# Narrower relative-position table and window loads with flat ends filled on GpSimd, and a reshuffled first gate block in the feed-forward

A Trainium2 kernel in raw Bass, reviewed for correctness before it was run.

## The reference

~~~python
import numpy as np
import jax
import jax.numpy as jnp
def _softmax(x, axis=-1):
    return jax.nn.softmax(x, axis=axis)
def _gelu(x):
    return jax.nn.gelu(x, approximate=True)
def _silu(x):
    return jax.nn.silu(x)
def _sigmoid(x):
    return jax.nn.sigmoid(x)
def _layernorm(x, axis=-1, eps=1e-05):
    m = jnp.mean(x, axis=axis, keepdims=True)
    v = jnp.var(x, axis=axis, keepdims=True)
    return (x - m) / jnp.sqrt(v + eps)
def _scatter_add(tgt, idx, src, axis=0):
    return tgt.at[idx].add(src)
def _segment_sum(src, seg, n):
    return jax.ops.segment_sum(src, seg, n)
kernel_name = 'mk_decoder_postln_d1_seqx_r4_d2bd4b'
def setup_inputs(seed: int=0):
    np.random.seed(seed)
    _w = jnp.asarray
    def _rec_inputs():
        import jax
        import jax.numpy as jnp
        _rk = jax.random.key(seed)
        x = 7.22e-05 + 1 * jax.random.normal(jax.random.fold_in(_rk, 1), (4, 1024, 256), jnp.float32)
        _lenS = 1024 - jax.random.randint(jax.random.fold_in(_rk, 7), (4,), 0, max(1, 1024 // 4) + 1, jnp.int32)
        _lenS2 = 154 - jax.random.randint(jax.random.fold_in(_rk, 8), (4,), 0, max(1, 154 // 4) + 1, jnp.int32)
        _ctx_1024P = jax.random.normal(jax.random.fold_in(_rk, 11), (4, 16, 256), jnp.float32)
        _ctx_1024c = jax.random.dirichlet(jax.random.fold_in(_rk, 511), 0.3 * jnp.ones((16,), jnp.float32), (4, 154))
        _ctx_1024t = jnp.einsum('bsk,bkd->bsd', _ctx_1024c, _ctx_1024P)
        _ctx_1024t = _ctx_1024t * jax.lax.rsqrt(jnp.mean(jnp.square(_ctx_1024t)) + 1e-12) * 0.953939
        ctx_1024 = 4.13588e-05 + 0.999923 * (_ctx_1024t + 0.3 * jax.random.normal(jax.random.fold_in(_rk, 611), (4, 154, 256), jnp.float32))
        return (x, ctx_1024)
    x, ctx_1024 = _rec_inputs()
    def _L0_attn_setup():
        import jax, jax.numpy as jnp
        import numpy as np
        HIDDEN = 256
        NUM_HEADS = 16
        HEAD = HIDDEN // NUM_HEADS
        LEFT = 64
        RIGHT = 8
        NUM_POS = LEFT + RIGHT + 1
        key = jax.random.key(seed)
        ks = jax.random.split(key, 10)
        s = 1.0 / np.sqrt(HIDDEN)
        return {'hidden_states': jax.random.normal(ks[0], (4, 512, HIDDEN), jnp.float32), 'Wq': jax.random.normal(ks[1], (HIDDEN, HIDDEN), jnp.float32) * s, 'bq': jax.random.normal(ks[2], (HIDDEN,), jnp.float32) * 0.01, 'Wk': jax.random.normal(ks[3], (HIDDEN, HIDDEN), jnp.float32) * s, 'bk': jax.random.normal(ks[4], (HIDDEN,), jnp.float32) * 0.01, 'Wv': jax.random.normal(ks[5], (HIDDEN, HIDDEN), jnp.float32) * s, 'bv': jax.random.normal(ks[6], (HIDDEN,), jnp.float32) * 0.01, 'Wo': jax.random.normal(ks[7], (HIDDEN, HIDDEN), jnp.float32) * s, 'bo': jax.random.normal(ks[8], (HIDDEN,), jnp.float32) * 0.01, 'dist_emb': jax.random.normal(ks[9], (NUM_POS, HEAD), jnp.float32)}
    _L0_attn_all = _L0_attn_setup()
    _L0_attn_in = {k: v for k, v in _L0_attn_all.items() if k in ('Wq', 'bq', 'Wk', 'bk', 'Wv', 'bv', 'Wo', 'bo', 'dist_emb')}
    del _L0_attn_all
    def _L0_xattn_setup():
        import jax, jax.numpy as jnp
        import numpy as np
        B, SQ, SK, D = (4, 512, 512, 256)
        key = jax.random.key(seed)
        ks = jax.random.split(key, 8)
        s = 1.0 / np.sqrt(D)
        return {'input_seq': jax.random.normal(ks[0], (B, SQ, D), jnp.float32), 'condition_seq': jax.random.normal(ks[1], (B, SK, D), jnp.float32), 'Wq': jax.random.normal(ks[2], (D, D), jnp.float32) * s, 'bq': jnp.zeros((D,), jnp.float32), 'Wk': jax.random.normal(ks[3], (D, D), jnp.float32) * s, 'bk': jnp.zeros((D,), jnp.float32), 'Wv': jax.random.normal(ks[4], (D, D), jnp.float32) * s, 'bv': jnp.zeros((D,), jnp.float32)}
    _L0_xattn_all = _L0_xattn_setup()
    _L0_xattn_in = {k: v for k, v in _L0_xattn_all.items() if k in ('Wq', 'bq', 'Wk', 'bk', 'Wv', 'bv')}
    del _L0_xattn_all
    def _L0_ffn_setup():
        import jax, jax.numpy as jnp
        import numpy as np
        BLOCK = 32
        W_BITS = 4
        ACT_BITS = 16
        def act_qdq(x):
            qmax = 2.0 ** (ACT_BITS - 1) - 1.0
            scale = jnp.maximum(jnp.max(jnp.abs(x)) / qmax, 1e-12)
            return jnp.clip(jnp.round(x / scale), -qmax - 1.0, qmax) * scale
        def fixed_qdq_u16(x):
            scale = 1.0 / 65536.0
            return jnp.clip(jnp.round(x / scale), 0.0, 65535.0) * scale
        def lpbq_dequant(w):
            O, I = w.shape
            qmax = 2.0 ** (W_BITS - 1) - 1.0
            wb = w.reshape(O, I // BLOCK, BLOCK)
            s = jnp.maximum(jnp.max(jnp.abs(wb), axis=-1, keepdims=True) / qmax, 1e-12)
            wq = jnp.clip(jnp.round(wb / s), -qmax - 1.0, qmax) * s
            return wq.reshape(O, I)
        key = jax.random.key(seed)
        k1, k2, k3, k4 = jax.random.split(key, 4)
        B, S, H, I = (2, 1024, 256, 768)
        x = jax.random.normal(k1, (B, S, H), jnp.float32)
        w_gate = jax.random.normal(k2, (I, H), jnp.float32) * 0.02
        w_up = jax.random.normal(k3, (I, H), jnp.float32) * 0.02
        w_down = jax.random.normal(k4, (H, I), jnp.float32) * 0.02
        return {'x': x, 'w_gate': w_gate, 'w_up': w_up, 'w_down': w_down}
    _L0_ffn_all = _L0_ffn_setup()
    _L0_ffn_in = {k: v for k, v in _L0_ffn_all.items() if k in ('w_gate', 'w_up', 'w_down')}
    del _L0_ffn_all
    return {'x': x, 'ctx_1024': ctx_1024, 'L0_attn_Wq': _L0_attn_in['Wq'], 'L0_attn_bq': _L0_attn_in['bq'], 'L0_attn_Wk': _L0_attn_in['Wk'], 'L0_attn_bk': _L0_attn_in['bk'], 'L0_attn_Wv': _L0_attn_in['Wv'], 'L0_attn_bv': _L0_attn_in['bv'], 'L0_attn_Wo': _L0_attn_in['Wo'], 'L0_attn_bo': _L0_attn_in['bo'], 'L0_attn_dist_emb': _L0_attn_in['dist_emb'], 'L0_xattn_Wq': _L0_xattn_in['Wq'], 'L0_xattn_bq': _L0_xattn_in['bq'], 'L0_xattn_Wk': _L0_xattn_in['Wk'], 'L0_xattn_bk': _L0_xattn_in['bk'], 'L0_xattn_Wv': _L0_xattn_in['Wv'], 'L0_xattn_bv': _L0_xattn_in['bv'], 'L0_ffn_w_gate': _L0_ffn_in['w_gate'], 'L0_ffn_w_up': _L0_ffn_in['w_up'], 'L0_ffn_w_down': _L0_ffn_in['w_down']}
def reference(x, ctx_1024, L0_attn_Wq, L0_attn_bq, L0_attn_Wk, L0_attn_bk, L0_attn_Wv, L0_attn_bv, L0_attn_Wo, L0_attn_bo, L0_attn_dist_emb, L0_xattn_Wq, L0_xattn_bq, L0_xattn_Wk, L0_xattn_bk, L0_xattn_Wv, L0_xattn_bv, L0_ffn_w_gate, L0_ffn_w_up, L0_ffn_w_down):
    import jax
    import jax.numpy as jnp
    def _L0_attn_ref(hidden_states, Wq, bq, Wk, bk, Wv, bv, Wo, bo, dist_emb):
        import jax, jax.numpy as jnp
        import numpy as np
        HIDDEN = 256
        NUM_HEADS = 16
        HEAD = HIDDEN // NUM_HEADS
        LEFT = 64
        RIGHT = 8
        NUM_POS = LEFT + RIGHT + 1
        B, L, H = hidden_states.shape
        scale = 1.0 / np.sqrt(HEAD)
        def proj(W, b):
            return (hidden_states @ W.T + b).reshape(B, L, NUM_HEADS, HEAD).transpose(0, 2, 1, 3)
        q = proj(Wq, bq)
        k = proj(Wk, bk)
        v = proj(Wv, bv)
        attn = jnp.einsum('bhld,bhrd->bhlr', q, k) * scale
        dist = jnp.arange(L)[None, :] - jnp.arange(L)[:, None]
        dist = jnp.clip(dist, -LEFT, RIGHT) + LEFT
        pos_emb = dist_emb[dist]
        rel = jnp.einsum('bhld,lrd->bhlr', q, pos_emb) * scale
        attn = jax.nn.softmax(attn + rel, axis=-1)
        out = jnp.einsum('bhlr,bhrd->bhld', attn, v)
        out = out.transpose(0, 2, 1, 3).reshape(B, L, H)
        return out @ Wo.T + bo
    def _L0_xattn_ref(input_seq, condition_seq, Wq, bq, Wk, bk, Wv, bv):
        import jax, jax.numpy as jnp
        import numpy as np
        B, SQ, SK, D = (4, 512, 512, 256)
        q = jnp.einsum('bsd,ed->bse', input_seq, Wq) + bq
        k = jnp.einsum('btd,ed->bte', condition_seq, Wk) + bk
        v = jnp.einsum('btd,ed->bte', condition_seq, Wv) + bv
        scores = jnp.einsum('bse,bte->bst', q, k)
        attn = jax.nn.softmax(scores, axis=-1)
        attended = jnp.einsum('bst,bte->bse', attn, v)
        return attended
    def _L0_ffn_ref(x, w_gate, w_up, w_down):
        import jax, jax.numpy as jnp
        import numpy as np
        BLOCK = 32
        W_BITS = 4
        ACT_BITS = 16
        def act_qdq(x):
            qmax = 2.0 ** (ACT_BITS - 1) - 1.0
            scale = jnp.maximum(jnp.max(jnp.abs(x)) / qmax, 1e-12)
            return jnp.clip(jnp.round(x / scale), -qmax - 1.0, qmax) * scale
        def fixed_qdq_u16(x):
            scale = 1.0 / 65536.0
            return jnp.clip(jnp.round(x / scale), 0.0, 65535.0) * scale
        def lpbq_dequant(w):
            O, I = w.shape
            qmax = 2.0 ** (W_BITS - 1) - 1.0
            wb = w.reshape(O, I // BLOCK, BLOCK)
            s = jnp.maximum(jnp.max(jnp.abs(wb), axis=-1, keepdims=True) / qmax, 1e-12)
            wq = jnp.clip(jnp.round(wb / s), -qmax - 1.0, qmax) * s
            return wq.reshape(O, I)
        x = act_qdq(x)
        up = act_qdq(x @ lpbq_dequant(w_up).T)
        gate = act_qdq(x @ lpbq_dequant(w_gate).T)
        sig = fixed_qdq_u16(jax.nn.sigmoid(gate))
        gate = act_qdq(gate * sig)
        o = act_qdq(gate * up)
        return o @ lpbq_dequant(w_down).T
    x = _layernorm(x + _L0_attn_ref(x, L0_attn_Wq, L0_attn_bq, L0_attn_Wk, L0_attn_bk, L0_attn_Wv, L0_attn_bv, L0_attn_Wo, L0_attn_bo, L0_attn_dist_emb), axis=-1)
    x = _layernorm(x + _L0_xattn_ref(x, ctx_1024, L0_xattn_Wq, L0_xattn_bq, L0_xattn_Wk, L0_xattn_bk, L0_xattn_Wv, L0_xattn_bv), axis=-1)
    x = _layernorm(x + _L0_ffn_ref(x, L0_ffn_w_gate, L0_ffn_w_up, L0_ffn_w_down), axis=-1)
    return x
_drawn_inputs = setup_inputs
def setup_inputs(seed=0):
    import zlib
    import numpy as np
    out = dict(_drawn_inputs(seed))
    spreads = {'L0_xattn_bq': (0.0, 0.1), 'L0_xattn_bk': (0.0, 0.8), 'L0_xattn_bv': (0.0, 0.1)}
    factors = {'L0_attn_bq': 8.0, 'L0_attn_bk': 8.0, 'L0_attn_bo': 2.683}
    for name, (base, spread) in spreads.items():
        noise = np.random.default_rng([zlib.crc32(name.encode()), seed]).standard_normal(out[name].shape)
        drawn = base * np.exp(spread * noise) if base else spread * noise
        out[name] = jnp.asarray(drawn.astype(out[name].dtype))
    for name, factor in factors.items():
        out[name] = (out[name] * factor).astype(out[name].dtype)
    return out
~~~

## The kernel before

This version passed the check below.

Parts that the change does not touch are left out, as marked.

~~~python
import concourse.bass as bass
from concourse import mybir
from contextlib import ExitStack
F32 = mybir.dt.float32
F32R = mybir.dt.float32r
BF16 = mybir.dt.bfloat16
I16 = mybir.dt.int16
U16T = mybir.dt.uint16
ALU = mybir.AluOpType
ACT = mybir.ActivationFunctionType
AX = mybir.AxisListType
P = 128
B, L, D = 4, 1024, 256
N = B * L
NH, HD = 16, 16
LEFT, RIGHT = 64, 8
NJ = LEFT + RIGHT
G = 4
NIT = B * NH // G
HALF = 512
TL = L // P
PADL = P
TW = PADL + NJ + P
WIN = LEFT + P + RIGHT
ZL = LEFT
STEPS = 32
KR = 6 * HD
NP_BUF = 4
LC = 154
FI = 768
FT = FI // P
NBLK = N // HALF
NSC = 5
EPS = 1e-5
QMAX = 32767.0
U16 = 65536.0
TINY = 1e-12
MAGIC = 1.5 * 2.0 ** 23
RMAX = bass.bass_isa.ReduceOp.max
NR = 4
def self_attention(nc, sem, ad, xT, wqT, wkT, wvT, bq, bk, bv, emb, part_of_row, e_lo, e_hi, ident,
                   w_up, w_gate, w_down, wdq, idf, shared, ahead):
    NT = 2 * NIT
    QS = 3
    NW = 3
    NPR = 3
    NB = 3
    LEAD = 8
    CH = 16
    WRAP = RIGHT
    LP = 184
    NC = LP + NJ
    TWID = NC + P
    WID = 2 * P
    VW = HD + 1
    NEG = -3.0e38
    BLKS = 2 * B
    ROW_AT = {0: 0, 1: 1, 3: 2, 4: 3}
    OUT_AT, SHIFT_AT = 2, 5
    SIDE = LEFT + WRAP
    ctx = ExitStack()
    with ctx:
        def sb(name, shape, dt=F32):
            return ctx.enter_context(nc.sbuf_tensor(name, shape, dt))
        def dram(name, shape, dt=F32):
            return nc.dram_tensor(name, shape, dt, kind="Internal").ap()
# ... lines 67 to 70 left out
        psT = ctx.enter_context(nc.psum_tensor("scoresT", [P, NB, HALF], F32))
        psO = ctx.enter_context(nc.psum_tensor("attn_out", [P, HALF], F32))
        psX = ctx.enter_context(nc.psum_tensor("scores_for_max", [P, 2, L], F32))
# ... lines 74 to 112 left out
        t_full = sem("t_full")
        t_read = sem("t_read")
        x_full = sem("x_full")
        x_read = sem("x_read")
        pv_done = sem("pv_done")
        o_copied = sem("o_copied")
        o_rec = sem("o_rec")
        r_padded = sem("r_padded")
        w_cut = sem("w_cut")
        m_left = sem("m_left")
        m_top = sem("m_top")
        m_small = sem("m_small")
        m_ready = sem("m_ready")
        an_ready = sem("an_ready")
        s_dve = sem("s_dve")
        w_in = sem("w_in")
        w_deq = sem("w_deq")
        w_out = sem("w_out")
        qT = sb("qT", [P, QS, G, L], BF16)
# ... lines 132 to 144 left out
        with ExitStack() as early:
            def sbe(name, shape, dt=F32):
                return early.enter_context(nc.sbuf_tensor(name, shape, dt))
# ... lines 148 to 168 left out
        NCONST = 3 + 6
        PART_OUT = ((2, 2, 4, 4), (2, 2, 2, 2))
        VAL_OUT = (2, 1)
        order = [("row", T, j) for T in range(3) for j in range(4)] + [("shift", 0, 0)]
        FIRST = len(order)
# ... lines 174 to 198 left out
        SHIFT_STEP = (7, 0)
# ... lines 200 to 209 left out
        def _(sp):
# ... lines 211 to 214 left out
            for dst, src in ((colb[:, 0:2], bq), (colb[:, 2:4], bk)):
                sp.dma_start(dst, src).then_inc(s_bias, 16)
            for dst, src in ((wk, wkT), (wv, wvT)):
                sp.dma_start(dst[:], src.rearrange("(c p) n -> p c n", p=P)).then_inc(s_w, 16)
            load_x(1)
            for dst, src in ((bvt[:], bv), (idf[:], ident), (embr[:], emb)):
                sp.dma_start(dst, src).then_inc(s_const, 16)
            for slot, p in enumerate((0, 1, 0, 1, 0, 2)):
                first = (0, 3, 5)[p] * HD
                sp.dma_start(prow[HD * slot:HD * (slot + 1)], part_of_row[first:first + HD]).then_inc(s_const, 16)
            def store_part(k, n):
                b, hf = k // 2, k % 2
                cols = slice(hf * HALF, (hf + 1) * HALF)
                sp.wait_ge(a_low, 4 * k + n + 1)
                for gg in range(2):
                    dst = (qd, kd)[n // 2][4 * b + 2 * (n % 2) + gg].rearrange("t r h n -> (r h) t n")
                    src = part[gg * G * HD:(gg + 1) * G * HD, hf, n]
                    sp.dma_start(dst[:, :, cols], src).then_inc(st_part[hf][n], 16)
                    if n >= 2 and hf == 0:
                        sp.dma_start(dst[:, :, L:L + WRAP], src[:, :, 0:WRAP]).then_inc(st_part[hf][n], 16)
            def store_values(k):
                b, hf = k // 2, k % 2
# ... lines 237 to 239 left out
                if hf == 0:
                    sp.dma_start(vd[b, L:L + WRAP], vs[0:WRAP, hf, 0].rearrange("p h r -> p (h r)")).then_inc(st_val[hf], 16)
            def three(t, i, p0, p1, lo, hi):
                return t[i, p0:p1].rearrange("t r h n -> (t r) h n")[:, :, lo:hi]
# ... lines 244 to 249 left out
            def load_k(i):
                k, s = kT[:, i % 2], ld_k[i % 2]
                sp.dma_start(k[0:32], three(kd, i, 0, 2, WRAP, L + WRAP)).then_inc(s, 16)
                sp.dma_start(k[32:64], three(kd, i, 0, 2, WRAP, L + WRAP)).then_inc(s, 16)
                sp.dma_start(k[64:80], three(kd, i, 0, 1, WRAP, L + WRAP)).then_inc(s, 16)
                sp.dma_start(k[80:96], three(kd, i, 2, 3, WRAP, L + WRAP)).then_inc(s, 16)
            def load_max_operands(i):
                q, k, s = qX[:, i % 2], kX[:, i % 2], ld_x[i % 2]
# ... lines 258 to 263 left out
                sp.dma_start(q[112:128], three(qd, i, 1, 2, 0, L)).then_inc(s, 16)
            def load_v(i):
                src = vd[i // 4, WRAP:WRAP + L, G * VW * (i % 4):G * VW * (i % 4 + 1)]
                sp.dma_start(vS[:, i % 2], src.rearrange("(t p) c -> p t c", p=P)).then_inc(ld_v[i % 2], 16)
            def load_windows(T):
                for j in range(4):
                    sp.wait_ge(st_row[j], 16 * (T + 1))
                for h in range(G):
                    first = ((T % 2 * G + h) * HALF) * TWID + P
                    src = bass.AP(tab.tensor, first, [[TWID - 1, P], [P * TWID, 4], [1, WID]])
                    sp.dma_start(win[:, T % NW, :, h, :], src).then_inc(ld_w[T % NW], 16)
            def store_row(T, j):
                sp.wait_ge(r_padded, 4 * T + j + 1)
                if T >= 2:
                    sp.wait_ge(ld_w[(T - 2) % NW], 16 * G * ((T - 2) // NW + 1))
                dst = tab[T % 2].rearrange("h (t p) n -> t p h n", p=P)[j, :, :, 0:NC]
                sp.dma_start(dst, rows[:, j]).then_inc(st_row[j], 16)
            def place_shift(T):
                sp.wait_ge(t_read, entries_to("shift", T, 0))
                for h in range(G):
                    sp.dma_start(qT[96:102, q_slot(T // 2), h, T % 2 * HALF:(T % 2 + 1) * HALF],
                                 sh[6 * h:6 * h + 6, T % 2]).then_inc(sh_in[T % 2], 16)
            def store_attn(T):
                sp.wait_ge(an_ready, T + 1)
                dst = ad[T // 2][T % 2 * HALF:(T % 2 + 1) * HALF, :].rearrange("(t p) n -> p t n", p=P)
                sp.dma_start(dst, an[T % 2]).then_inc(an_out[T % 2], 16)
            sp.wait_ge(s_zero, 1)
            for r in range(2):
                for h in range(G):
                    sp.dma_start(tab[r, h].rearrange("(t p) n -> p t n", p=P)[:, :, NC:TWID],
                                 zero[:, :].rearrange("p (t n) -> p t n", n=P)).then_inc(s_pads, 16)
            def stored(n, k):
                for hf in range(2):
                    sp.wait_ge(st_part[hf][n], 16 * PART_OUT[hf][n] * ((k - hf) // 2 + 1))
            def store_parts(k, *projections):
                for n in projections:
                    store_part(k, n)
            def store_rows(T, *tiles):
                for j in tiles:
                    store_row(T, j)
# ... lines 304 to 311 left out
            load_max_operands(0)
            store_parts(2, 2)
            store_rows(0, 0)
            store_parts(2, 3)
            store_rows(0, 1)
            store_values(2)
            store_parts(3, 0)
            store_rows(0, 2, 3)
            store_parts(3, 1)
            sp.wait_ge(s_pads, 16 * 2 * G)
            load_windows(0)
            load_q(1)
            store_rows(1, 0)
            store_parts(3, 2)
            store_rows(1, 1)
            store_parts(3, 3)
            store_rows(1, 2, 3)
            store_values(3)
            store_parts(4, 0, 1)
# ... lines 331 to 339 left out
            for par in range(2):
                sp.dma_start(kT[99:102, par, :, (TL - 1) * P:L - WRAP], none[0:3, :, 0:P - WRAP]).then_inc(s_wrap, 16)
            for k in range(5, BLKS - 1):
                store_parts(k, 0, 1, 2, 3)
# ... lines 344 to 398 left out
        def _(pool):
# ... lines 400 to 404 left out
            nc.gpsimd.memset(vs[:, :, :, :, HD:VW], 1.0).then_inc(s_ones, 1)
            nc.gpsimd.memset(zero[:], 0.0).then_inc(s_zero, 1)
            link(nc.gpsimd.memset(mcol[:], 0.0))
            def low(k, n):
# ... lines 409 to 411 left out
            def add_value_bias(k, v):
                pool.wait_ge(a_vc, 2 * k + v + 1)
                to = vs[:, k % 2, 2 * v:2 * v + 2, :, 0:HD]
                nc.gpsimd.tensor_tensor(to, to, bvt[:].rearrange("p (h d) -> p h d", d=HD).unsqueeze(1).to_broadcast([P, 2, NH, HD]),
                                        ALU.add).then_inc(a_v, 1)
            def pad_row(T, j):
                pool.wait_ge(t_read, entries_to("row", T, j))
                nc.gpsimd.tensor_copy(rows[:, j, :, 0:LP], rows[:, j, :, LP:LP + 1].to_broadcast([P, G, LP])).then_inc(r_padded, 1)
            def cut_window(T):
                pool.wait_ge(m_top, T + 1)
                cut = win[:, T % NW, 0, :, 0:P - WRAP] if T % 2 == 0 else win[:, T % NW, 3, :, WID - WRAP:WID]
                nc.gpsimd.memset(cut, 0.0).then_inc(w_cut, 1)
            def shift_of(T):
                w = win[:, T % NW, :, :, 0]
                parts = [mcol[:, T % 2, :, 0:6 * G].rearrange("p q (h v t) -> p v q h t", v=2, t=3)[:, :, :, :, t] for t in range(3)]
                both = shift[:].rearrange("p v (q h) -> p v q h", h=G)
                rest = srem[:].rearrange("p v (q h) -> p v q h", h=G)
                pool.wait_ge(ld_w[T % NW], 16 * G * (T // NW + 1))
                link(nc.gpsimd.tensor_scalar(both[:, 1], w, -1.0, None, ALU.mult))
                pool.wait_ge(m_top, T + 1)
                if T >= 2:
                    pool.wait_ge(t_full, entries_to("shift", T - 2, 0))
                link(nc.gpsimd.tensor_copy(parts[0], both))
                link(nc.gpsimd.tensor_tensor(rest, both, parts[0], ALU.subtract))
                link(nc.gpsimd.tensor_copy(parts[1], rest))
                nc.gpsimd.tensor_tensor(parts[2], rest, parts[1], ALU.subtract).then_inc(m_ready, 1)
            def normalise(T):
                pool.wait_ge(o_rec, T + 1)
                if T >= 2:
                    pool.wait_ge(an_out[T % 2], 16 * (T // 2))
                o = ov[:, T % 2].rearrange("p (q h r) -> p q h r", h=G, r=32)
                nc.gpsimd.tensor_tensor(an[T % 2].rearrange("p q (h d) -> p (q h) d", d=HD),
                                        o.rearrange("p q h r -> p (q h) r")[:, :, 0:HD],
                                        orec[:, T % 2].unsqueeze(2).to_broadcast([P, 16, HD]), ALU.mult).then_inc(an_ready, 1)
            for k, n in steps:
                if (k, n) == (0, 4):
                    pool.wait_ge(s_const, 16 * NCONST)
                    pool.wait_ge(s_ones, 1)
                if n < 4:
                    low(k, n)
                else:
                    add_value_bias(k, n - 4)
                if (k, n) in rows_after:
                    pad_row(*rows_after[k, n])
                if (k, n) == (6, 4):
                    shift_of(0)
                    cut_window(0)
            for T in range(NT):
                if T + 3 < NT:
                    pad_row(T + 3, 0)
                    pad_row(T + 3, 1)
                if T:
                    normalise(T - 1)
                if T == NT - 1:
                    pool.wait_ge(m_ready, NT)
                    nc.gpsimd.partition_all_reduce(srem[:, 0, 0:1], srem[:, 1, 0:1], P, RMAX)
                if T + 3 < NT:
                    pad_row(T + 3, 2)
                if T + 1 < NT:
                    shift_of(T + 1)
                    cut_window(T + 1)
                if T + 3 < NT:
                    pad_row(T + 3, 3)
            normalise(NT - 1)
        @block.scalar
        def _(act):
            act.wait_ge(s_prep, 2)
            nc.scalar.activation(spare[:], colc[:, 0:1], ACT.Identity)
            def high(k, n):
                hf = k % 2
                if k >= 2:
                    act.wait_ge(st_part[hf][n], 16 * PART_OUT[hf][n] * (k // 2))
                act.wait_ge(a_full, 6 * k + 1 + n)
                nc.scalar.activation(part[:, hf, n, 0, :], a_bank(n), ACT.Identity, bias=colc[:, n:n + 1]).then_inc(a_high, 1)
            def middle(k, n):
                hf = k % 2
# ... lines 488 to 503 left out
            def copy_row(T, j):
                bank = take("row", T, j)
                if T:
                    act.wait_ge(st_row[j], 16 * T)
                nc.scalar.activation(rows[:, j, :, LP:NC], bank[:, 0:G * NJ].rearrange("p (h n) -> p h n", h=G), ACT.Copy).then_inc(t_read, 1)
            def copy_shift(T):
                bank = take("shift", T, 0)
# ... lines 511 to 560 left out
        def _(dve):
# ... lines 562 to 566 left out
            dve.wait_ge(s_wq, 16)
            nc.vector.tensor_scalar(wq[:], wq[:], 0.25, None, ALU.mult).then_inc(a_wq, 1)
            dve.wait_ge(s_bias, 32)
            nc.vector.tensor_scalar(colc[:, 0:2], colb[:, 0:2], 0.25, None, ALU.mult).then_inc(s_prep, 1)
            nc.vector.tensor_copy(colc[:, 2:4], colb[:, 2:4]).then_inc(s_prep, 1)
            def prepare_embedding():
# ... lines 573 to 582 left out
                link(nc.vector.scalar_tensor_tensor(embS[:], embp[:, 2, :], prow[:, 2:3], embt[:, 0, :], ALU.mult, ALU.add))
                nc.vector.tensor_scalar(nidb[:], idf[:], -1.0, None, ALU.mult).then_inc(s_prep, 1)
            def ones_row(par, h):
                nc.vector.memset(kT[96:102, par, h], 1.0).then_inc(s_bufs, 1)
            def remainder(k, n):
# ... lines 588 to 591 left out
                nc.vector.scalar_tensor_tensor(rem[:, hf, n, :], a_bank(n), colc[:, n:n + 1], part[:, hf, n, 0, :],
                                               ALU.add, ALU.subtract).then_inc(a_rem, 1)
            def chunk(T, c):
                q4, h, n = c // G, c % G, CH * T + c
# ... lines 596 to 599 left out
                if c == 0:
                    dve.wait_ge(ld_w[T % NW], 16 * G * (T // NW + 1))
                    if T >= 2:
                        dve.wait_ge(m_top, T - 1)
# ... lines 604 to 606 left out
                last = nc.vector.tensor_tensor_reduce(junk[:, n % 2, 0:z - a], bank[:, a:z], win[:, T % NW, q4, h, u:u + z - a],
                                                      1.0, NEG, ALU.add, ALU.max, mx[:, T % 2, q4, h, 1:2])
                if a > 0:
                    last = nc.vector.tensor_reduce(mx[:, T % 2, q4, h, 0:1], bank[:, 0:a], AX.X, ALU.max)
                if z < L:
                    last = nc.vector.tensor_reduce(mx[:, T % 2, q4, h, 2:3], bank[:, z:L], AX.X, ALU.max)
                last.then_inc(x_read, 1)
                if c == CH - 1:
                    dve.wait_ge(x_read, n + 1)
                    nc.vector.tensor_tensor(mx[:, T % 2, :, :, 3], mx[:, T % 2, :, :, 0], win[:, T % NW, :, :, 0], ALU.add).then_inc(m_left, 1)
                    if T:
                        dve.wait_ge(m_ready, T)
                    dve.wait_ge(m_left, T + 1)
                    nc.vector.tensor_reduce(shift[:, 0], mx[:, T % 2].rearrange("p q h s -> p (q h) s")[:, :, 1:4], AX.X, ALU.max).then_inc(m_top, 1)
            def reciprocals(T):
                dve.wait_ge(t_read, entries_to("out", T, 0))
                if T >= 2:
                    dve.wait_ge(an_ready, T - 1)
                o = ov[:, T % 2].rearrange("p (g r) -> p g r", r=32)
                nc.vector.reciprocal(orec[:, T % 2], o[:, :, HD]).then_inc(o_rec, 1)
            def dequantise(j):
# ... lines 628 to 633 left out
                link(nc.vector.tensor_scalar(w, w, MAGIC, MAGIC, ALU.add, ALU.subtract))
                nc.vector.tensor_tensor(v, v, ws[:, j].unsqueeze(2).to_broadcast([P, FT * D // 32, 32]), ALU.mult).then_inc(w_deq, 1)
            for k, n in steps:
                if n < 4:
# ... lines 638 to 661 left out
        def _(pe):
# ... lines 663 to 718 left out
                mm(psX[:, n % 2, 0:HALF], qT[0:64, q_slot(i), h, lo:lo + P], kX[0:64, i % 2, h, :], start=True, stop=True)
                mm(psX[:, n % 2, HALF:L], qX[64:128, i % 2, h, lo:lo + P], kX[64:128, i % 2, h, :], start=True,
                   stop=True).then_inc(x_full, 1)
            def scores(T, kt, h):
                i, hf = T // 2, T % 2
                if kt == 0 and h == 0:
                    pe.wait_ge(sh_in[hf], 16 * G * (i + 1))
                    pe.wait_ge(ld_k[i % 2], 16 * 4 * (i // 2 + 1))
                    pe.wait_ge(ld_w[T % NW], 16 * G * (T // NW + 1))
                if kt == TL - 1 and h == 0:
                    pe.wait_ge(w_cut, T + 1)
                bank = bank_for("score", T, G * kt + h)
                k = kT[:, i % 2, h, kt * P:(kt + 1) * P]
                q = qT[:, q_slot(i), h, hf * HALF:(hf + 1) * HALF]
                w = win[:, T % NW, :, h, :]
                side = (kt + 1) % TL - 4 * hf
                if kt == TL - 1 and hf == 1:
                    cut = 0
                elif 0 <= side < 3:
                    cut = side * P + SIDE
                else:
                    cut = min(max((side + 1) * P, 0), HALF)
                near = [(qt - 4 * hf, qt - kt) for qt in (kt, kt + 1) if 4 * hf <= qt < 4 * hf + 4]
                if kt == TL - 1 and hf == 0:
                    near = [(0, 1)]
                pieces = [(a, e, r) for a, e, r in ((0, cut, KR + 3), (cut, HALF, KR + 6)) if a < e]
                for n, (a, e, r) in enumerate(pieces):
                    last = mm(bank[:, a:e], k[0:r], q[0:r, a:e], start=(n == 0), stop=not near and n == len(pieces) - 1,
# ... lines 747 to 841 left out
def decoder_rest(nc, sem, idf, shared, ahead, wdq, out):
    h2d = nc.dram_tensor("second_norm", [NBLK, HALF, D], F32, kind="Internal").ap()
    ud = nc.dram_tensor("up_raw", [NBLK, P, FT * HALF], F32, kind="Internal").ap()
    xd = nc.dram_tensor("x_parts", [NBLK - 2, 2, P, 2 * HALF], F32, kind="Internal").ap()
    with ExitStack() as ctx:
        def sb(name, shape, dt=F32):
            return ctx.enter_context(nc.sbuf_tensor(name, shape, dt))
# ... lines 849 to 867 left out
        ps = ctx.enter_context(nc.psum_tensor("banks", [P, 8, HALF], F32))
# ... lines 869 to 886 left out
        def norm_rstd(pool, i, hf, wait):
            wait(pool, l_aggr, i + 1)
            nc.gpsimd.tensor_scalar(rstd[:, hf, :], mv[:, hf, :, 1], EPS, None, ALU.add).then_inc(l_eps, 1)
            nc.gpsimd.tensor_scalar(shift[:, hf, :], mv[:, hf, :, 0], -1.0, None, ALU.mult).then_inc(l_eps, 1)
            wait(pool, l_eps, 3 * i + 2)
            nc.gpsimd.tensor_tensor(rstd[:, hf, :], rstd[:, hf, :], neg_half[:].to_broadcast([P, 4]), ALU.pow).then_inc(l_eps, 1)
            wait(pool, l_eps, 3 * i + 3)
            nc.gpsimd.tensor_tensor(shift[:, hf, :], shift[:, hf, :], rstd[:, hf, :], ALU.mult).then_inc(l_rstd, 1)
        def norm_rstd_alone(pool, i, hf, wait):
            wait(pool, l_aggr, i + 1)
            k = 3 * 2 * NBLK + i - 2 * NBLK
            nc.gpsimd.tensor_scalar(rstd[:, hf, :], mv[:, hf, :, 1], EPS, None, ALU.add).then_inc(l_eps, 1)
            wait(pool, l_eps, k + 1)
            nc.gpsimd.tensor_tensor(rstd[:, hf, :], rstd[:, hf, :], neg_half[:].to_broadcast([P, 4]), ALU.pow).then_inc(l_rstd, 1)
        def norm_scalar(act, i, hf, h, to, wait):
            wait(act, l_rstd, i + 1)
# ... lines 903 to 912 left out
        def largest_of(dve, k):
            nc.vector.tensor_reduce(top[:, k:k + 1], amax[:, k, :], AX.X, ALU.max).then_inc(t_top, 1)
        def scale_of(dve, k, link, done, coarse=None, source=None):
            dve.wait_ge(t_all, k + 1)
            largest = top_all[:, k:k + 1] if source is None else source
            if coarse is not None:
                dve.wait_ge(link, done)
                nc.vector.tensor_tensor(largest, largest, coarse, ALU.mult).then_inc(link, 1)
                done += 1
                dve.wait_ge(link, done)
            nc.vector.tensor_scalar(step[:, k:k + 1], largest, 1.0 / QMAX, TINY, ALU.mult, ALU.max).then_inc(link, 1)
            done += 1
            dve.wait_ge(link, done)
            if coarse is None:
                nc.vector.reciprocal(inv[:, k:k + 1], step[:, k:k + 1]).then_inc(t_inv, 1)
            else:
                nc.vector.reciprocal(inv[:, k:k + 1], step[:, k:k + 1]).then_inc(link, 1)
                dve.wait_ge(link, done + 1)
                nc.vector.tensor_tensor(inv[:, k:k + 1], inv[:, k:k + 1], coarse, ALU.mult).then_inc(t_inv, 1)
        def scale_pool(pool, k):
            pool.wait_ge(t_top, k + 1)
# ... lines 934 to 938 left out
def cross_attention(nc, sem, ahead, wdq, h2d, idf, wuh, wul, wgh, wgl, wdT, xr, neg_half, magic, s_half, amax, top, top_all, t_top, t_all, ps, l_sum, l_rstd,
                    norm_stats, norm_rstd, norm_scalar, norm_apply, largest_of, scale_of, scale_pool):
    TAIL = LC - P
    ROW = 32
    W_GROUPS = 9
    ctx = ExitStack()
    with ctx:
        def sb(name, shape, dt=F32):
            return ctx.enter_context(nc.sbuf_tensor(name, shape, dt))
# ... lines 948 to 1204 left out
        def _(dve):
            def sum_front(n):
                dve.wait_ge(d_bo, n + 1)
                dve.wait_ge(d_y, n + 1)
                nc.vector.tensor_tensor(h[:, n % 2].rearrange("p q d -> p (q d)"), pair(ps[:, 4:6, :]),
                                        xt[n % 2].rearrange("p q d -> p (q d)"), ALU.add).then_inc(l_sum, 1)
                norm_stats(dve, norm_of[f"front{n}"], n % 2, h[:, n % 2], wait)
            def values(k, to):
                dve.wait_ge(c_v, k + 1)
                rows = slice(0, (P, 2 * ROW)[k])
                nc.vector.tensor_tensor(to[:], pair(ps[rows, 6:8, :]).rearrange("p (b d) -> p b d", d=D),
                                        bvt[rows].unsqueeze(1).to_broadcast([rows.stop, B, D]), ALU.add).then_inc(c_vin, 1)
            def largest_scores(n):
                dve.wait_ge(d_s, n + 1)
# ... lines 1219 to 1275 left out
        def _(pe):
# ... lines 1277 to 1283 left out
            def turn_at(n):
# ... lines 1285 to 1289 left out
                last.then_inc(t_turned, 1)
            def keys(name, weights, src, m):
                to = begin(name)
                for j in range(2):
# ... lines 1294 to 1297 left out
                last.then_inc(t_turned, 1)
            def values(src, rows):
                for b in range(B):
                    for c in range(2):
# ... lines 1302 to 1419 left out
def feed_forward(nc, sem, spare, shared, h2d, ud, xd, wgh, wgl, wuh, wul, wdT, xr, ps, magic, coarse, step, inv, t_inv, amax,
                 largest_of, scale_of, scale_pool, l_sum, norm_stats, norm_rstd, norm_apply, out):
    M_ALL = FT * NBLK
    BANKS = 8
    UP = list(reversed(range(NBLK)))
    KEPT = [NBLK - 2, NBLK - 1]
    ORDER = KEPT + [j for j in range(NBLK) if j not in KEPT]
    THIRDS = [slice(t * 2 * HALF, (t + 1) * 2 * HALF) for t in range(3)]
    WHOLE = [slice(0, FT * HALF)]
    def pieces(k):
        return WHOLE if k else THIRDS
    def handed(k, t):
        return t + 1 if k == 0 else k + len(THIRDS)
    ctx = ExitStack()
    with ctx:
        def sb(name, shape, dt=F32):
            return ctx.enter_context(nc.sbuf_tensor(name, shape, dt))
# ... lines 1437 to 1531 left out
        def _(pool):
            def split_down(j):
                c = slice(j * HALF, (j + 1) * HALF)
                plain = wdT[:].rearrange("p m d -> p (m d)")[:, c]
                pool.wait_ge(f_full, M_ALL)
                nc.gpsimd.tensor_copy(wdh[:, c], plain).then_inc(wd_high, 1)
                pool.wait_ge(wd_high, j + 1)
                nc.gpsimd.tensor_tensor(wdl[:, c], plain, wdh[:, c].bitcast(F32), ALU.subtract).then_inc(wd_low, 1)
            scale_pool(pool, 1)
            pool.wait_ge(f_xg, NBLK)
            for n in range(NBLK):
                if n >= 2:
                    pool.wait_ge(f_g2, handed(n - 2, 2))
                for t, c in enumerate(pieces(n)):
                    pool.wait_ge(f_sig, handed(n, t))
                    nc.gpsimd.tensor_scalar(sig[n % 2][:, c], raw[:, n, c], U16, 1.0, ALU.mult, ALU.mult).then_inc(f_si, 1)
                if 2 <= n < 5:
                    split_down(n - 2)
            scale_pool(pool, 2)
            scale_pool(pool, 3)
            scale_pool(pool, 4)
            for n in range(NBLK + 1):
                norm_rstd(pool, 2 * NBLK + n, n % 2 if n < NBLK else 2, wait)
        @block.scalar
        def _(act):
            def round_rows(n):
                nc.scalar.activation(xi[:, :, n, :], xr[:, :, n, :], ACT.Identity, scale=inv[:, 0:1]).then_inc(f_xi, 1)
            def empty(k, to):
                act.wait_ge(f_full, k + 1)
                nc.scalar.activation(to, ps[:, k % BANKS, :], ACT.Identity, scale=step[:, 0:1]).then_inc(f_out, 1)
            def cols(m):
                return slice(m * HALF, (m + 1) * HALF)
            def round_gate(n):
                if n >= 2:
                    act.wait_ge(f_g2, handed(n - 2, 2))
                for c in pieces(n):
                    nc.scalar.activation(gi[n % 2][:, c], raw[:, n, c], ACT.Identity, scale=inv[:, 1:2]).then_inc(f_gi, 1)
            def sigmoid(n):
                for t, c in enumerate(pieces(n)):
                    act.wait_ge(f_gi, handed(n, t))
                    nc.scalar.activation(raw[:, n, c], gi[n % 2][:, c], ACT.Sigmoid, scale=step[:, 1:2]).then_inc(f_sig, 1)
            def empty_up(j, first, last):
                if first == 0 and j >= 2:
                    act.wait_ge(u_st[j % 2], 16 * (j // 2))
                    act.wait_ge(f_umax, j - 1)
                for m in range(first, last):
                    empty(M_ALL + FT * j + m, ub[j % 2][:, cols(m)])
            def round_up(k):
                j = ORDER[k]
                if k >= 2:
                    act.wait_ge(f_o, handed(k - 2, 2))
                if j not in KEPT:
                    act.wait_ge(u_ld[j % 2], 16 * (j // 2 + 1))
                nc.scalar.activation(ui[k % 2], ub[j % 2], ACT.Identity, scale=inv[:, 2:3]).then_inc(f_ui, 1)
            def round_gated(k):
                if k >= 2:
                    act.wait_ge(f_o, handed(k - 2, 2))
                for c in pieces(k):
                    nc.scalar.activation(gi[k % 2][:, c], raw[:, UP[ORDER[k]], c], ACT.Identity, scale=inv[:, 3:4]).then_inc(f_g2i, 1)
            round_rows(0)
            round_rows(1)
            for n in range(NBLK):
                if n + 2 < NBLK:
                    round_rows(n + 2)
                for m in range(FT):
                    empty(FT * n + m, raw[:, n, cols(m)])
            nc.scalar.activation(spare[:], magic[:, 1:2], ACT.Sigmoid)
            empty_up(0, 0, FT // 2)
            act.wait_ge(t_inv, 2)
            round_gate(0)
            for n in range(NBLK):
                sigmoid(n)
                if n:
                    empty_up(n, 0, FT // 2)
                if n + 1 < NBLK:
                    round_gate(n + 1)
                empty_up(n, FT // 2, FT)
            act.wait_ge(t_inv, 3)
            round_up(0)
            act.wait_ge(t_inv, 4)
            for k in range(NBLK):
                round_gated(k)
                if k < NBLK - 1:
                    round_up(k + 1)
            act.wait_ge(t_inv, 5)
            def round_product(n, c):
                nc.scalar.activation(raw[:, n, c], raw[:, n, c], ACT.Identity, bias=magic[:, 0:1], scale=inv[:, 4:5]).then_inc(o_r, 1)
            def high_part(n, t):
                act.wait_ge(o_r, handed(n, t))
                if n:
                    act.wait_ge(o_read, 3 * (n - 1) + t + 1)
                nc.scalar.activation(oh[t], raw[:, n, THIRDS[t]], ACT.Identity, bias=magic[:, 1:2]).then_inc(o_high, 1)
            for t in range(3):
                round_product(0, THIRDS[t])
# ... lines 1626 to 1634 left out
        def _(dve):
            def split_rows(n):
# ... lines 1637 to 1642 left out
                nc.vector.tensor_tensor(xl[:, n % 2], xi[:, :, n, :], xh[:, n % 2].bitcast(F32), ALU.subtract).then_inc(f_xg, 1)
            def largest(k, n, src, done):
                nc.vector.tensor_reduce(amax[:, k, n:n + 1], src, AX.X, ALU.max, apply_absolute_value=True).then_inc(done, 1)
            def largest_up(j):
                dve.wait_ge(f_out, M_ALL + FT * (j + 1))
# ... lines 1648 to 1657 left out
            dve.wait_ge(f_out, M_ALL)
            largest(1, NBLK, raw[:, NBLK - 1, 4 * HALF:FT * HALF], f_gmax)
            dve.wait_ge(f_gmax, NBLK + 1)
            largest_of(dve, 1)
            scale_of(dve, 1, f_link, 0)
            dve.wait_ge(t_inv, 2)
            nc.vector.tensor_scalar(coarse[:, 0:1], step[:, 1:2], 1.0 / U16, None, ALU.mult).then_inc(f_link, 1)
            for n in range(NBLK):
                for t, c in enumerate(pieces(n)):
                    dve.wait_ge(f_si, handed(n, t))
                    nc.vector.tensor_tensor(raw[:, n, c], gi[n % 2][:, c], sig[n % 2][:, c], ALU.mult).then_inc(f_g2, 1)
                largest_up(n)
                if n == NBLK - 1:
                    dve.wait_ge(f_umax, NBLK)
                    largest_of(dve, 2)
                dve.wait_ge(f_g2, handed(n, 2))
                if n < NBLK - 1:
                    largest(3, n, raw[:, n, :], f_g2max)
            largest(3, NBLK - 1, raw[:, NBLK - 1, 0:4 * HALF], f_g2max)
# ... lines 1677 to 1681 left out
            dve.wait_ge(t_inv, 4)
            nc.vector.tensor_tensor(coarse[:, 1:2], step[:, 2:3], step[:, 3:4], ALU.mult).then_inc(f_link, 1)
            for k in range(NBLK):
                n = UP[ORDER[k]]
                dve.wait_ge(f_ui, k + 1)
                for t, c in enumerate(pieces(k)):
                    dve.wait_ge(f_g2i, handed(k, t))
                    nc.vector.tensor_tensor(raw[:, n, c], gi[k % 2][:, c], ui[k % 2][:, c], ALU.mult).then_inc(f_o, 1)
                dve.wait_ge(f_o, handed(k, 2))
                largest(4, n, raw[:, n, :], f_omax)
            dve.wait_ge(f_omax, NBLK)
# ... lines 1693 to 1699 left out
            def begin(k, n, queries):
# ... lines 1701 to 1708 left out
                y = ps[:, 2 * b:2 * b + 2, :].rearrange("p a (q d) -> p (a q) d", d=D)[:, rows]
                nc.vector.scalar_tensor_tensor(r[:, rows], y, step[:, 4:5], r[:, rows], ALU.mult, ALU.add).then_inc(l_sum, 1)
                norm_stats(dve, 2 * NBLK + k, n % 2 if k < NBLK else 2, r, wait, queries)
            def finish(k, n, queries):
# ... lines 1713 to 1780 left out
def build(nc, xT, wqT, wkT, wvT, bq, bk, bv, emb, part_of_row, e_lo, e_hi, ident,
          x, woT, bo, ctxT, xwq, xwkT, xwvT, xbq, xbk, xbv, w_up, w_gate, w_down, out):
    with ExitStack() as sems:
        def sem(name):
            return sems.enter_context(nc.semaphore(name))
        ad = nc.dram_tensor("attn_all", [NIT, L, G * HD], F32, kind="Internal").ap()
        wdq = nc.dram_tensor("ffn_dequantised", [3, P, FT * D], F32, kind="Internal").ap()
        idf = sems.enter_context(nc.sbuf_tensor("idf", [P, P], F32))
        shared = sems.enter_context(nc.sbuf_tensor("shared", [P, 12 * HALF], F32))
# ... lines 1790 to 1793 left out
def kernel(**inputs):
# ... lines 1795 to 1805 left out
    arrays = {
        "xT": a["x"].reshape(N, D).T, "wqT": by_dim(a["L0_attn_Wq"].T), "wkT": by_dim(a["L0_attn_Wk"].T), "wvT": a["L0_attn_Wv"].T,
        "bq": by_dim(a["L0_attn_bq"]).reshape(2, P).T, "bk": by_dim(a["L0_attn_bk"]).reshape(2, P).T,
        "bv": np.broadcast_to(a["L0_attn_bv"], (P, D)), "emb": np.tile(e.T, (6, 1)), "part_of_row": part_of_row,
        "e_lo": np.tile(np.repeat(e[0], G), 2).reshape(P, 1), "e_hi": np.tile(np.repeat(e[NJ], G), 2).reshape(P, 1),
# ... lines 1811 to 1819 left out
    for name in arrays:
        arrays[name] = np.ascontiguousarray(arrays[name])
        args.append(nc.dram_tensor(name, arrays[name].shape, mybir.dt.from_np(arrays[name].dtype), kind="ExternalInput").ap())
    args.append(nc.dram_tensor("result", [NBLK, HALF, D], F32, kind="ExternalOutput").ap())
# ... lines 1824 to 1827 left out
~~~

## The change

The relative-position table drops 56 columns of left padding. The window loads therefore carry 200 columns instead of 256, and GpSimd fills the constant left end in SBUF for the 72 query rows that need it. The zero pads of the table are stored only as wide as each group of 32 rows is read, and the score matmuls cut every neighbouring tile at `SIDE`, including the fourth. In the feed-forward, the first gate block is quantised third by third with its sigmoid straight behind it. Its scaling to 16 bits moves from GpSimd to VectorE, so the pipeline starts sooner.

~~~diff
--- before.py
+++ after.py
@@ -47,12 +47,14 @@
     NB = 3
     LEAD = 8
     CH = 16
     WRAP = RIGHT
-    LP = 184
+    LP = 128
     NC = LP + NJ
     TWID = NC + P
     WID = 2 * P
+    ENDS = 4
+    FLAT = P - LEFT - WRAP
     VW = HD + 1
     NEG = -3.0e38
     BLKS = 2 * B
     ROW_AT = {0: 0, 1: 1, 3: 2, 4: 3}
@@ -118,8 +120,9 @@
         o_copied = sem("o_copied")
         o_rec = sem("o_rec")
         r_padded = sem("r_padded")
         w_cut = sem("w_cut")
+        w_flat = sem("w_flat")
         m_left = sem("m_left")
         m_top = sem("m_top")
         m_small = sem("m_small")
         m_ready = sem("m_ready")
@@ -269,10 +272,10 @@
                 for j in range(4):
                     sp.wait_ge(st_row[j], 16 * (T + 1))
                 for h in range(G):
                     first = ((T % 2 * G + h) * HALF) * TWID + P
-                    src = bass.AP(tab.tensor, first, [[TWID - 1, P], [P * TWID, 4], [1, WID]])
-                    sp.dma_start(win[:, T % NW, :, h, :], src).then_inc(ld_w[T % NW], 16)
+                    src = bass.AP(tab.tensor, first, [[TWID - 1, P], [P * TWID, 4], [1, WID - FLAT]])
+                    sp.dma_start(win[:, T % NW, :, h, FLAT:WID], src).then_inc(ld_w[T % NW], 16)
             def store_row(T, j):
                 sp.wait_ge(r_padded, 4 * T + j + 1)
                 if T >= 2:
                     sp.wait_ge(ld_w[(T - 2) % NW], 16 * G * ((T - 2) // NW + 1))
@@ -288,11 +291,13 @@
                 dst = ad[T // 2][T % 2 * HALF:(T % 2 + 1) * HALF, :].rearrange("(t p) n -> p t n", p=P)
                 sp.dma_start(dst, an[T % 2]).then_inc(an_out[T % 2], 16)
             sp.wait_ge(s_zero, 1)
             for r in range(2):
-                for h in range(G):
-                    sp.dma_start(tab[r, h].rearrange("(t p) n -> p t n", p=P)[:, :, NC:TWID],
-                                 zero[:, :].rearrange("p (t n) -> p t n", n=P)).then_inc(s_pads, 16)
+                for part_ in range(ENDS):
+                    rows_ = slice(part_ * P // ENDS, (part_ + 1) * P // ENDS)
+                    width = P - rows_.start
+                    dst = tab[r].rearrange("h (t p) n -> p (h t) n", p=P)[rows_, :, NC:NC + width]
+                    sp.dma_start(dst, zero[rows_, 0:width].unsqueeze(1).to_broadcast([P // ENDS, 4 * G, width])).then_inc(s_pads, 16)
             def stored(n, k):
                 for hf in range(2):
                     sp.wait_ge(st_part[hf][n], 16 * PART_OUT[hf][n] * ((k - hf) // 2 + 1))
             def store_parts(k, *projections):
@@ -317,9 +322,9 @@
             store_values(2)
             store_parts(3, 0)
             store_rows(0, 2, 3)
             store_parts(3, 1)
-            sp.wait_ge(s_pads, 16 * 2 * G)
+            sp.wait_ge(s_pads, 16 * 2 * ENDS)
             load_windows(0)
             load_q(1)
             store_rows(1, 0)
             store_parts(3, 2)
@@ -418,12 +423,13 @@
                 pool.wait_ge(t_read, entries_to("row", T, j))
                 nc.gpsimd.tensor_copy(rows[:, j, :, 0:LP], rows[:, j, :, LP:LP + 1].to_broadcast([P, G, LP])).then_inc(r_padded, 1)
             def cut_window(T):
                 pool.wait_ge(m_top, T + 1)
+                pool.wait_ge(w_flat, T + 1)
                 cut = win[:, T % NW, 0, :, 0:P - WRAP] if T % 2 == 0 else win[:, T % NW, 3, :, WID - WRAP:WID]
                 nc.gpsimd.memset(cut, 0.0).then_inc(w_cut, 1)
             def shift_of(T):
-                w = win[:, T % NW, :, :, 0]
+                w = win[:, T % NW, :, :, FLAT]
                 parts = [mcol[:, T % 2, :, 0:6 * G].rearrange("p q (h v t) -> p v q h t", v=2, t=3)[:, :, :, :, t] for t in range(3)]
                 both = shift[:].rearrange("p v (q h) -> p v q h", h=G)
                 rest = srem[:].rearrange("p v (q h) -> p v q h", h=G)
                 pool.wait_ge(ld_w[T % NW], 16 * G * (T // NW + 1))
@@ -434,8 +440,11 @@
                 link(nc.gpsimd.tensor_copy(parts[0], both))
                 link(nc.gpsimd.tensor_tensor(rest, both, parts[0], ALU.subtract))
                 link(nc.gpsimd.tensor_copy(parts[1], rest))
                 nc.gpsimd.tensor_tensor(parts[2], rest, parts[1], ALU.subtract).then_inc(m_ready, 1)
+            def fill_ends(T):
+                ends = win[0:SIDE, T % NW].rearrange("p q h n -> p (q h) n")
+                nc.gpsimd.tensor_copy(ends[:, :, 0:FLAT], ends[:, :, FLAT:FLAT + 1].to_broadcast([SIDE, 16, FLAT])).then_inc(w_flat, 1)
             def normalise(T):
                 pool.wait_ge(o_rec, T + 1)
                 if T >= 2:
                     pool.wait_ge(an_out[T % 2], 16 * (T // 2))
@@ -454,8 +463,9 @@
                 if (k, n) in rows_after:
                     pad_row(*rows_after[k, n])
                 if (k, n) == (6, 4):
                     shift_of(0)
+                    fill_ends(0)
                     cut_window(0)
             for T in range(NT):
                 if T + 3 < NT:
                     pad_row(T + 3, 0)
@@ -468,8 +478,9 @@
                 if T + 3 < NT:
                     pad_row(T + 3, 2)
                 if T + 1 < NT:
                     shift_of(T + 1)
+                    fill_ends(T + 1)
                     cut_window(T + 1)
                 if T + 3 < NT:
                     pad_row(T + 3, 3)
             normalise(NT - 1)
@@ -612,9 +623,9 @@
                     last = nc.vector.tensor_reduce(mx[:, T % 2, q4, h, 2:3], bank[:, z:L], AX.X, ALU.max)
                 last.then_inc(x_read, 1)
                 if c == CH - 1:
                     dve.wait_ge(x_read, n + 1)
-                    nc.vector.tensor_tensor(mx[:, T % 2, :, :, 3], mx[:, T % 2, :, :, 0], win[:, T % NW, :, :, 0], ALU.add).then_inc(m_left, 1)
+                    nc.vector.tensor_tensor(mx[:, T % 2, :, :, 3], mx[:, T % 2, :, :, 0], win[:, T % NW, :, :, FLAT], ALU.add).then_inc(m_left, 1)
                     if T:
                         dve.wait_ge(m_ready, T)
                     dve.wait_ge(m_left, T + 1)
                     nc.vector.tensor_reduce(shift[:, 0], mx[:, T % 2].rearrange("p q h s -> p (q h) s")[:, :, 1:4], AX.X, ALU.max).then_inc(m_top, 1)
@@ -724,8 +735,9 @@
                 if kt == 0 and h == 0:
                     pe.wait_ge(sh_in[hf], 16 * G * (i + 1))
                     pe.wait_ge(ld_k[i % 2], 16 * 4 * (i // 2 + 1))
                     pe.wait_ge(ld_w[T % NW], 16 * G * (T // NW + 1))
+                    pe.wait_ge(w_flat, T + 1)
                 if kt == TL - 1 and h == 0:
                     pe.wait_ge(w_cut, T + 1)
                 bank = bank_for("score", T, G * kt + h)
                 k = kT[:, i % 2, h, kt * P:(kt + 1) * P]
@@ -733,9 +745,9 @@
                 w = win[:, T % NW, :, h, :]
                 side = (kt + 1) % TL - 4 * hf
                 if kt == TL - 1 and hf == 1:
                     cut = 0
-                elif 0 <= side < 3:
+                elif 0 <= side < 4:
                     cut = side * P + SIDE
                 else:
                     cut = min(max((side + 1) * P, 0), HALF)
                 near = [(qt - 4 * hf, qt - kt) for qt in (kt, kt + 1) if 4 * hf <= qt < 4 * hf + 4]
@@ -1538,14 +1550,13 @@
                 pool.wait_ge(wd_high, j + 1)
                 nc.gpsimd.tensor_tensor(wdl[:, c], plain, wdh[:, c].bitcast(F32), ALU.subtract).then_inc(wd_low, 1)
             scale_pool(pool, 1)
             pool.wait_ge(f_xg, NBLK)
-            for n in range(NBLK):
+            for n in range(1, NBLK):
                 if n >= 2:
                     pool.wait_ge(f_g2, handed(n - 2, 2))
-                for t, c in enumerate(pieces(n)):
-                    pool.wait_ge(f_sig, handed(n, t))
-                    nc.gpsimd.tensor_scalar(sig[n % 2][:, c], raw[:, n, c], U16, 1.0, ALU.mult, ALU.mult).then_inc(f_si, 1)
+                pool.wait_ge(f_sig, handed(n, 0))
+                nc.gpsimd.tensor_scalar(sig[n % 2], raw[:, n, :], U16, 1.0, ALU.mult, ALU.mult).then_inc(f_si, 1)
                 if 2 <= n < 5:
                     split_down(n - 2)
             scale_pool(pool, 2)
             scale_pool(pool, 3)
@@ -1560,17 +1571,15 @@
                 act.wait_ge(f_full, k + 1)
                 nc.scalar.activation(to, ps[:, k % BANKS, :], ACT.Identity, scale=step[:, 0:1]).then_inc(f_out, 1)
             def cols(m):
                 return slice(m * HALF, (m + 1) * HALF)
-            def round_gate(n):
+            def round_gate(n, c):
                 if n >= 2:
                     act.wait_ge(f_g2, handed(n - 2, 2))
-                for c in pieces(n):
-                    nc.scalar.activation(gi[n % 2][:, c], raw[:, n, c], ACT.Identity, scale=inv[:, 1:2]).then_inc(f_gi, 1)
-            def sigmoid(n):
-                for t, c in enumerate(pieces(n)):
-                    act.wait_ge(f_gi, handed(n, t))
-                    nc.scalar.activation(raw[:, n, c], gi[n % 2][:, c], ACT.Sigmoid, scale=step[:, 1:2]).then_inc(f_sig, 1)
+                nc.scalar.activation(gi[n % 2][:, c], raw[:, n, c], ACT.Identity, scale=inv[:, 1:2]).then_inc(f_gi, 1)
+            def sigmoid(n, t, c):
+                act.wait_ge(f_gi, handed(n, t))
+                nc.scalar.activation(raw[:, n, c], gi[n % 2][:, c], ACT.Sigmoid, scale=step[:, 1:2]).then_inc(f_sig, 1)
             def empty_up(j, first, last):
                 if first == 0 and j >= 2:
                     act.wait_ge(u_st[j % 2], 16 * (j // 2))
                     act.wait_ge(f_umax, j - 1)
@@ -1597,15 +1606,17 @@
                     empty(FT * n + m, raw[:, n, cols(m)])
             nc.scalar.activation(spare[:], magic[:, 1:2], ACT.Sigmoid)
             empty_up(0, 0, FT // 2)
             act.wait_ge(t_inv, 2)
-            round_gate(0)
+            for t, c in enumerate(THIRDS):
+                round_gate(0, c)
+                sigmoid(0, t, c)
             for n in range(NBLK):
-                sigmoid(n)
                 if n:
+                    sigmoid(n, 0, WHOLE[0])
                     empty_up(n, 0, FT // 2)
                 if n + 1 < NBLK:
-                    round_gate(n + 1)
+                    round_gate(n + 1, WHOLE[0])
                 empty_up(n, FT // 2, FT)
             act.wait_ge(t_inv, 3)
             round_up(0)
             act.wait_ge(t_inv, 4)
@@ -1663,8 +1674,11 @@
             dve.wait_ge(t_inv, 2)
             nc.vector.tensor_scalar(coarse[:, 0:1], step[:, 1:2], 1.0 / U16, None, ALU.mult).then_inc(f_link, 1)
             for n in range(NBLK):
                 for t, c in enumerate(pieces(n)):
+                    if n == 0:
+                        dve.wait_ge(f_sig, t + 1)
+                        nc.vector.tensor_scalar(sig[0][:, c], raw[:, 0, c], U16, None, ALU.mult).then_inc(f_si, 1)
                     dve.wait_ge(f_si, handed(n, t))
                     nc.vector.tensor_tensor(raw[:, n, c], gi[n % 2][:, c], sig[n % 2][:, c], ALU.mult).then_inc(f_g2, 1)
                 largest_up(n)
                 if n == NBLK - 1:
~~~

## The check

The check is the build for the chip, then a run in the instruction-level simulator with its race detector on. The run must end, and the outputs must be finite and agree with the reference within bounds. The ways it can end:

A. it passes
B. a data race: two accesses to the same memory (SBUF, PSUM or DRAM) that nothing orders, a PSUM bank conflict among them
C. a semaphore race: a wait that different increments can meet, or an increment or clear that is not ordered with a wait and can change what the wait sees
D. deadlock or hang: instructions wait on each other for ever, whether the build finds the cycle, the simulator stops, or the run times out
E. NaN or inf turns up in an output or on the way
F. wrong values: finite, but they differ from the reference by more than the check allows
G. a read of memory that was never written or still holds another tile's data, or an access out of bounds
H. the build refuses the kernel: no space, an operand or instruction that the hardware rules do not allow, or a check of the builder such as low-precision accumulation
I. the chip stops the program with an error

## The review, before the run

**Table geometry.** Now `LP`=128, `NC`=200, `TWID`=328, `FLAT`=56. Window element u ≥ 56 of row p reads table column 72 − p + u. Band entry j therefore stays at u = 56 + p + j, as before. Columns read run from 128 − p to 327 − p, so no read leaves its row. At `FLAT` the column is 128 − p ≤ 128, which is the left value on every partition.

**Zero pads.** Rows from p0 get columns 200 to 327 − p0, and row p ≥ p0 reads up to 327 − p. Every pad read is written. Eight DMAs match `16 * 2 * ENDS`. The stride-0 source is a legal broadcast.

**`win` columns 0:56.**
- `fill_ends(T)` follows `shift_of(T)`, which waited for `ld_w` and `m_top` T+1. The load has landed and VectorE has finished window T.
- VectorE's own reads appear to start at `FLAT`: `WIN` is 200 = `WID - FLAT`. The lines that compute `u` are not shown.
- Reuse after three trips is ordered if `load_windows(T)` waits for PE's reads of T−3, as the old full-width load already required. PE then waits `w_flat` T+1.
- `cut_window` overlaps the fill and waits for `w_flat`.
- There are 32 fills for 32 waits. Scores already needed `shift_of(T)` through `sh_in`, so no cycle arises.

**Partitions 72..127 of columns 0:56** are never filled. With `0 <= side < 4`, side 3 gives cut 456, and its 56 remaining queries take the left value from the KR+6 rows. This is safe if the hidden near-window matmul takes its row count from `cut`. A hard-coded `q4 < 3` there would read unwritten bytes.

**Feed-forward counts.** `f_gi`, `f_sig`, `f_si` and `f_g2` each get 3 increments for block 0 and 1 for each later block, which matches `handed`. `sig[0]` is rewritten by GpSimd at n=2, after `f_g2` ≥ 3. The old `f_xg` guard on `sig` reaches VectorE through PE, ACT and `f_out`. ACT's block 0 needs nothing from VectorE's block 0, and no deadlock shows. Dropping the multiply by 1.0 is harmless.

**Least trusted: `f_si`.** It had one producer, GpSimd. Now VectorE issues the three block-0 increments through `nc.vector.tensor_scalar(sig[0][:, c], ...).then_inc(f_si, 1)`, and GpSimd issues the rest from `range(1, NBLK)`. VectorE waits `f_si` ≥ 1, 2, 3 during block 0.

What holds GpSimd's n=1 increment back until those waits have passed?
- `pool.wait_ge(f_g2, ...)` applies only for n ≥ 2.
- At n=1 GpSimd waits for `f_sig` ≥ 4.
- ACT reaches that through `round_gate(1, WHOLE[0])`, with no `f_g2` wait for n < 2, then `empty_up(0, ...)`, whose VectorE wait applies only for j ≥ 2, then `sigmoid(1)`.
- None of these observes VectorE's block 0.

The GpSimd increment is therefore unordered with VectorE's three. If VectorE is late, `f_si` ≥ 1 can be met by GpSimd's block 1 while VectorE's write of `sig[0]` is still in the pipe. The following `tensor_tensor` would then read it stale. The Trainium skill's VectorE page says that consecutive instructions on that engine do not make a read-after-write safe without a semaphore, so this wait is load-bearing.

By the likely timing VectorE finishes block 0 several microseconds before GpSimd's increment, so values would come out right. An order-based detector still sees one wait that two different increments can meet. From n=2 on, the `f_g2` wait restores order. A separate semaphore for VectorE's thirds, or an `f_g2` ≥ 3 wait before GpSimd's n=1 increment, would close it.

Chances: A 0.27, B 0.05, C 0.56, D 0.02, E 0.02, F 0.02, G 0.03, H 0.03, I 0.00.

Forecast: C.

## The result

The version failed with a semaphore race.

~~~text
SemaphoreRace: Pool (I-18954) increments semaphore 227:f_si from 3 to 4 and is not ordered after DVE (I-19472)'s wait for it >= 1, which can be met by DVE (I-19470) (incremented it to 1) and also by this update: on hardware the wait may pass after either.
~~~

## The repair

A later version passed the same check. Against the failing version:

~~~diff
--- before.py
+++ after.py
@@ -1469,18 +1469,19 @@
         f_xg = sem("f_xg")
         x_st = [sem(f"x_st{j}") for j in range(2)]
         x_ld = [sem(f"x_ld{j}") for j in range(2)]
         f_full = sem("f_full")
         f_out = sem("f_out")
         f_gmax = sem("f_gmax")
         f_gi = sem("f_gi")
         f_sig = sem("f_sig")
         f_si = sem("f_si")
+        f_s0 = sem("f_s0")
         f_g2 = sem("f_g2")
         f_g2max = sem("f_g2max")
         f_umax = sem("f_umax")
         f_g2i = sem("f_g2i")
         f_ui = sem("f_ui")
         f_o = sem("f_o")
         f_omax = sem("f_omax")
         f_link = sem("f_link")
         u_st = [sem(f"u_st{j}") for j in range(2)]
@@ -1671,20 +1672,22 @@
             dve.wait_ge(f_gmax, NBLK + 1)
             largest_of(dve, 1)
             scale_of(dve, 1, f_link, 0)
             dve.wait_ge(t_inv, 2)
             nc.vector.tensor_scalar(coarse[:, 0:1], step[:, 1:2], 1.0 / U16, None, ALU.mult).then_inc(f_link, 1)
             for n in range(NBLK):
                 for t, c in enumerate(pieces(n)):
                     if n == 0:
                         dve.wait_ge(f_sig, t + 1)
-                        nc.vector.tensor_scalar(sig[0][:, c], raw[:, 0, c], U16, None, ALU.mult).then_inc(f_si, 1)
-                    dve.wait_ge(f_si, handed(n, t))
+                        nc.vector.tensor_scalar(sig[0][:, c], raw[:, 0, c], U16, None, ALU.mult).then_inc(f_s0, 1)
+                        dve.wait_ge(f_s0, t + 1)
+                    else:
+                        dve.wait_ge(f_si, n)
                     nc.vector.tensor_tensor(raw[:, n, c], gi[n % 2][:, c], sig[n % 2][:, c], ALU.mult).then_inc(f_g2, 1)
                 largest_up(n)
                 if n == NBLK - 1:
                     dve.wait_ge(f_umax, NBLK)
                     largest_of(dve, 2)
                 dve.wait_ge(f_g2, handed(n, 2))
                 if n < NBLK - 1:
                     largest(3, n, raw[:, n, :], f_g2max)
             largest(3, NBLK - 1, raw[:, NBLK - 1, 0:4 * HALF], f_g2max)
~~~

## Which parts matter

Each of these was run through the same check:

- only the part of the repair at lines 1478 to 1478 (from `f_g2 = sem("f_g2")`) of the failing version: failed with a semaphore race, as before

## Why

**The cause.** Before the change only GpSimd incremented `f_si`. The change gives it a second producer. VectorE now scales the three thirds of block 0 with `nc.vector.tensor_scalar(sig[0][:, c], raw[:, 0, c], U16, None, ALU.mult).then_inc(f_si, 1)`. GpSimd keeps the later blocks, in a loop that now starts at `range(1, NBLK)`. VectorE's waits stay as `dve.wait_ge(f_si, handed(n, t))`, which for block 0 are ≥ 1, ≥ 2 and ≥ 3.

Those waits are meant to be met by VectorE's own increments. A semaphore does not record who incremented it, so GpSimd's increment must be held back until it can no longer stand in for one of VectorE's. Nothing holds back the increment at n = 1:

- In GpSimd's loop, `pool.wait_ge(f_g2, handed(n - 2, 2))` stands under `if n >= 2`. At n = 1 the only wait in the loop is `pool.wait_ge(f_sig, handed(n, 0))`, with `handed(1, 0)` = 1 + 3 = 4.
- The fourth `f_sig` comes from ScalarE's `sigmoid(1, 0, WHOLE[0])`. ScalarE reaches it through `round_gate(1, WHOLE[0])`, whose `f_g2` wait also starts at n = 2, and `empty_up(0, FT // 2, FT)`, whose `f_umax` wait starts at j = 2.
- So no wait shown on this path observes VectorE's multiplies of block 0. PE's lines are left out, but the tool's message confirms that the order is missing.

**The message.** In the simulated run GpSimd's increment came fourth, "from 3 to 4", and the waits were met as intended. The tool objects that this increment "is not ordered after DVE (I-19472)'s wait for it >= 1". That wait can be met by VectorE's first increment, or by GpSimd's if GpSimd were earlier. By the same path the waits for 2 and 3 are open too; the tool names the first.

From n = 2 the order exists: GpSimd waits for `f_g2` ≥ `handed(0, 2)` = 3, which comes after VectorE's third multiply and so after all three waits.

**The repair.** It gives block 0 its own semaphore. VectorE increments `f_s0` and waits with `dve.wait_ge(f_s0, t + 1)`, and only VectorE's own increments can meet that. `f_si` has one producer again, with one increment per block n ≥ 1. The wait becomes `dve.wait_ge(f_si, n)`, because GpSimd's increment for block n is now the n-th.

This is a cure. The wait between writing `sig[0][:, c]` and reading it is kept, and the second source that could satisfy it is gone.

**Which lines matter.** The declaration `f_s0 = sem("f_s0")` alone was run and failed with a semaphore race as before, since nothing uses it. The work is in the VectorE hunk, which cannot be built without that name. Inside the hunk the three changes belong together. If only the increment moved to `f_s0`, VectorE's old wait for `f_si` ≥ 2 in block 0 would need GpSimd's n = 2 increment, which itself waits for `f_g2` ≥ 3, and would never be met (not run).

The table, window, `fill_ends` and `cut` changes are untouched by the repair, and the repaired version passes, so they play no part.

**Not settled.** A GpSimd wait for `f_g2` ≥ 3 before its n = 1 increment should also order it, by the same reading (not run). The runs do not show a wrong value.

## On a chip

It could do harm: if VectorE ran late enough, GpSimd's increment could stand in for one of VectorE's, and the multiply could read `sig[0]` before the preceding write is visible, because the Trainium skill's VectorE page measures stale same-engine reads when no semaphore separates two consecutive instructions. The cases it measures are a one-column value and the tail of a tile; a full-width read like this one is not among them. In the simulated run the increment came fourth, and the code puts a whole-block rounding, three bank copies, a whole-block sigmoid and GpSimd's own pass before it, so VectorE would have to fall behind all of that for the window to open; no chip run is shown.

## The review in hindsight

The review chose the right letter and the right pair of instructions. The deciding step was to notice that `f_si` "had one producer, GpSimd" and now has two, and then to ask "What holds GpSimd's n=1 increment back until those waits have passed?". It answered by walking ScalarE's path and finding that every guard there that could observe VectorE's block 0 starts at n ≥ 2 or j ≥ 2.

It also kept two questions apart. By timing the values would come out right, yet the order is missing, and the message fits both: the increment went "from 3 to 4", and it "is not ordered after" the wait. Counts alone would have hidden the fault: `f_si` still totals 10 and every wait still matches `handed`.

Its first remedy, a separate semaphore for VectorE's thirds, is the one that later passed. Its other remedy was not run. The places it left open, such as the near-window matmul's row count for the fourth tile, did no harm in this check: the repaired version passes with them unchanged.

## What to carry to other kernels

When part of a loop's work moves to another engine, list the producers of every semaphore involved. If one now has two, prove for each increment that no earlier wait can be met by it in place of the increments meant, and look first at the trips that guards such as `if n >= 2` leave out. Matching totals and a right order in the simulated run do not prove it. A separate semaphore for each producing engine took the question away here, but then every threshold on the old one must be counted again.
